# A change to a kernel

A Trainium2 kernel in raw Bass. Each change is traced through the code before it is run; then its result is given, and at the end why.

## The inputs

From the reference program:

~~~python
kernel_name = 'mk_flamingo_gated_d1_seqx_r4_84fd6c'
~~~

The reference program's inputs, by name, type and shape:

~~~text
x: float32 [4, 1024, 256]
ctx_768: float32 [4, 77, 192]
g_xattn: float32 [1]
g_ffn: float32 [1]
L0_xattn_ln1_g: float32 [256]
L0_xattn_ln1_b: float32 [256]
L0_xattn_ln2_g: float32 [192]
L0_xattn_ln2_b: float32 [192]
L0_xattn_Wq: float32 [256, 256]
L0_xattn_bq: float32 [256]
L0_xattn_Wk: float32 [192, 256]
L0_xattn_bk: float32 [256]
L0_xattn_Wv: float32 [192, 256]
L0_xattn_bv: float32 [256]
L0_xattn_Wo: float32 [256, 256]
L0_xattn_bo: float32 [256]
L0_ffn_gate_w: float32 [256, 8]
L0_ffn_gate_b: float32 [8]
L0_ffn_w1: float32 [8, 256, 1024]
L0_ffn_b1: float32 [8, 1024]
L0_ffn_w2: float32 [8, 1024, 256]
L0_ffn_b2: float32 [8, 256]
~~~

## The kernel

This version passes the check below. Parts that the changes do not touch are left out, as marked.

~~~python
import concourse.bass as bass
from concourse import mybir
from contextlib import ExitStack
def gated_attention_and_routed_experts(
    nc, x, ctx_768, g_xattn, g_ffn, ln1_g, ln1_b, ln2_g, ln2_b, Wq, bq, Wk, bk, Wv, bv, Wo, bo,
    gate_w, gate_b, w1, b1, w2, b2, out,
):
    F32, F16, I32, U32 = mybir.dt.float32, mybir.dt.float16, mybir.dt.int32, mybir.dt.uint32
    U8 = mybir.dt.uint8
    ALU = mybir.AluOpType
    ACT = mybir.ActivationFunctionType
    AX = mybir.AxisListType
    ds = bass.ds
    P = 128
    B, L, D = x.shape
    _, LC, DC = ctx_768.shape
    E, _, H = w1.shape
    KO = 2
    T = L // P
    NT = B * T
    ND = D // P
    NH = H // P
# ... lines 23 to 25 left out
    S = (KO * N + E * (P - 1)) // P
# ... lines 27 to 31 left out
    EB = 2
# ... lines 33 to 44 left out
    with ExitStack() as ctx:
        def sb(name, shape, dt=F32):
            return ctx.enter_context(nc.sbuf_tensor(name, shape, dt))
        def sem(name):
            return ctx.enter_context(nc.semaphore(name))
        hid = ctx.enter_context(nc.psum_tensor("hid", [P, 2 * H], F32))
        bank = [hid[:, i * 512:(i + 1) * 512] for i in range(4)]
        bank += [ctx.enter_context(nc.psum_tensor(f"bank{i}", [P, 512], F32)) for i in range(4, 8)]
        w1h = sb("w1h", [P, E * ND * H], F16)
        w1l = sb("w1l", [P, E * ND * H], F16)
        w2h = sb("w2h", [P, E * NH * D], F16)
        w2l = sb("w2l", [P, E * NH * D], F16)
# ... lines 57 to 66 left out
        xTh = [carve(2 * ND * P, F16) for _ in range(2)]
        hb = carve(NH * P)
        hh, hl = [carve(NH * P, F16)], [carve(NH * P, F16)]
        assert off[0] <= RAW
        hh.append(carve(NH * P, F16))
        hl.append(carve(NH * P, F16))
# ... lines 73 to 83 left out
        ident = sb("ident", [P, P])
        ones = sb("ones", [P, P])
        ones16 = sb("ones16", [P, P], F16)
        before16 = sb("before16", [P, P], F16)
        ident16 = sb("ident16", [P, P], F16)
# ... lines 89 to 106 left out
        sc = w2l[:, (E - EB) * NH * D:E * NH * D].bitcast(F32)
# ... lines 108 to 115 left out
        sc1 = w2h[:, (E - EB) * NH * D:E * NH * D].bitcast(F32)
        WqT = sc1[:, 0:ND * D].rearrange("p (c d) -> p c d", c=ND)
        WoT = sc1[:, ND * D:2 * ND * D].rearrange("p (c d) -> p c d", c=ND)
        assert soff[0] <= EB * NH * D // 2
        sc2 = w1l[:, (E - EB) * ND * H:E * ND * H].bitcast(F32)
# ... lines 121 to 123 left out
        sc3 = w1h[:, (E - EB) * ND * H:E * ND * H].bitcast(F32)
# ... lines 125 to 128 left out
        ln2r = sc3[:, so:so + 2 * DC].rearrange("p (c d) -> p c d", c=2)
        so += 2 * DC
        bor = sc3[:, so:so + DX]
        so += DX
        b1row = sc3[0:E * NH, so:so + P]
        assert so + P <= EB * ND * H // 2
        def parked(w, e):
            return w[:, e * ND * H:(e + 2) * ND * H].bitcast(F32)
        raw_1 = [r[:, 0:ND * H] for r in raw] + [parked(w, e) for e in (E - 2 * EB, E - EB) for w in (w1h, w2h)]
        raw_2 = [r[:, ND * H:] for r in raw] + [parked(w, e) for e in (E - 2 * EB, E - EB) for w in (w1l, w2l)]
        raw_of = [0, 1, 2, 3, 4, 5, 0, 1]
        raw_turn = [1, 1, 1, 1, 1, 1, 2, 2]
        junk = [((w1l, e), (w2l, e)) for e in range(4)] + [((w1l, 3), (w2l, 3)), ((w2h, 3), (w2l, 3)),
                                                          ((w1l, 5), (w2l, 5)), ((w1l, 6), (w1l, 7))]
        uq = sb("uq", [P, ND])
        st2 = sb("st2", [P, B, 6])
        mv2 = sb("mv2", [P, B, 2])
        rs2 = sb("rs2", [P, B])
        KQ = [sb(f"KQ{c}", [P, B, LX]) for c in range(ND)]
        cst = sb("cst", [P, NC])
        VO = sb("VO", [P, B * DX])
        adr = VO[96:97, 0:E * NA].bitcast(I32).rearrange("p (e n) -> p e n", e=E)
        xb = [sb(f"xb{i}", [P, T, DX]) for i in range(2)]
        xext = sb("xext", [P, T, XW])
# ... lines 153 to 158 stand in the diff
        rs = [sb(f"rs{b}", [P, T]) for b in range(2)]
        nms = sb("nms", [P, T])
        prT = [sb(f"prT{i}", [P, P]) for i in range(2)]
        psum_p = sb("psum_p", [P, T])
        rsum = sb("rsum", [P, T])
        lg = sb("lg", [P, T, E])
        lgd = sb("lgd", [P, T, E])
        ex = sb("ex", [P, T, E])
        mx = sb("mx", [P, T, 8])
        ix = sb("ix", [P, T, 8], U32)
        ixf = sb("ixf", [P, KO, T])
        oh = sb("oh", [P, KO, T, E])
        msk = sb("msk", [P, T, E])
        msk16 = sb("msk16", [P, T, E], F16)
        gs = sb("gs", [P, T])
        gr = sb("gr", [P, T])
        ge = sb("ge", [P, T, E])
        macc = sb("macc", [P, E], F16)
        msum = sb("msum", [P, E])
        ohp = sb("ohp", [P, KO * T, E])
        lp = sb("lp", [P, KO * T])
        dest = sb("dest", [P, KO * T], I32)
        ssq = sb("ssq", [P, E, 3])
# ... lines 182 to 187 left out
        scl = sb("scl", [P, E, 2])
# ... lines 189 to 210 left out
        pad_c16 = sb("pad_c16", [P, 2, E], F16)
# ... lines 212 to 284 left out
        s_t1 = sem("s_t1")
        s_xT = sem("s_xT")
        s_sc = sem("s_sc")
        s_si = sem("s_si")
# ... lines 289 to 311 left out
        s_gr = sem("s_gr")
        s_gtg = sem("s_gtg")
        s_ge = sem("s_ge")
        s_gx = sem("s_gx")
        s_outd = sem("s_outd")
        s_pos = sem("s_pos")
        s_ohp = sem("s_ohp")
        s_lp = sem("s_lp")
        s_msum = sem("s_msum")
        s_macc = sem("s_macc")
        s_ssq = sem("s_ssq")
        s_nrm = sem("s_nrm")
        s_nrmc = sem("s_nrmc")
        s_bnd = sem("s_bnd")
        s_bnd2 = sem("s_bnd2")
        s_msb = sem("s_msb")
        s_sclr = sem("s_sclr")
        s_scl = sem("s_scl")
        s_hi1 = sem("s_hi1")
        s_lo = sem("s_lo")
        s_lo1 = sem("s_lo1")
        s_gg = sem("s_gg")
        s_inve = sem("s_inve")
        s_b1e = sem("s_b1e")
# ... lines 336 to 341 stand in the diff
        g_mm1 = sem("g_mm1")
        g_tb = sem("g_tb")
        g_hb = sem("g_hb")
        g_hh = sem("g_hh")
        g_hl = sem("g_hl")
        g_mm2 = sem("g_mm2")
        g_y1 = sem("g_y1")
        g_q = sem("g_q")
        g_y2 = sem("g_y2")
        g_out = sem("g_out")
        s_raw = [sem(f"s_raw{k}") for k in range(6)]
        g_xg = [sem(f"g_xg{u}") for u in range(U)]
        def tile_tokens(ap, b):
            return ap[ds(b * L, L), :].rearrange("(p i) d -> p i d", p=P)
        x_rows = x.rearrange("b l d -> (b l) d")
        out_rows = out.rearrange("b l d -> (b l) d")
        w1_v = w1.rearrange("e (c p) h -> p (e c) h", p=P)
        w2_v = w2.rearrange("e (c p) d -> p (e c) d", p=P)
        def turned(b, i):
            return bank[i % 2 if b < NB else 7][:, 0:ND * P]
        def scored(b, i):
            return bank[2 + i % 2 if b < NB else 6][:, 0:LX]
        def prob_T(b, i):
            return bank[4 if b < NB else 6][0:LC, 0:P]
        def attended(b, i):
            return bank[5 + i % 2 if b < NB else 7][:, 0:DX]
        vo_bank = [0, 1, 4, 5]
        placed = bank[7][:, 0:T * E].rearrange("p (t e) -> p t e", t=T)
        counted = bank[7][:, 0:E]
        turned_row = bank[7][0:1, P:2 * P]
# ... lines 372 to 377 stand in the diff
            return [(b, s - AT[b]) for b in range(NB, B) if 0 <= s - AT[b] <= 14]
        def round_of(s):
            for b in range(B):
                if s < FULL[b]:
                    return b
            return B
        def slots_of(r):
            return slice(FULL[r - 1] if r else 0, FULL[r] if r < B else S)
        block = ctx.enter_context(nc.Block())
        @block.sync
        def _(sp):
            def row(ap, n):
                return ap.rearrange("(a n) -> a n", a=1).to_broadcast([P, n])
            sp.dma_start(ctx_s[0:LC, :, :], ctx_768.rearrange("b l d -> l b d")).then_inc(s_ctx, 16)
            sp.dma_start(ln2r[:, 0, :], row(ln2_g, DC)).then_inc(s_ctx, 16)
            sp.dma_start(ln2r[:, 1, :], row(ln2_b, DC)).then_inc(s_ctx, 16)
            for j, g in enumerate((g_xattn, g_ffn)):
                sp.dma_start(gates_in[:, j:j + 1], row(g, 1)).then_inc(s_small, 16)
            sp.dma_start(bor[:, 0:D], row(bo, D)).then_inc(s_small, 16)
            sp.dma_start(gbr[:], row(gate_b, E)).then_inc(s_small, 16)
            with nc.allow_non_contiguous_dma(reason="columns of small vectors"):
                for dst, src in ((ln1c[:, 0:ND], ln1_g), (ln1c[:, ND:2 * ND], ln1_b), (bqc[:], bq),
                                 (bkc[:], bk), (bvc[:], bv), (boc[:], bo)):
                    sp.dma_start(dst, src.rearrange("(c p) -> p c", p=P)).then_inc(s_small, 16)
            sp.dma_start(b1row, b1.rearrange("e (c p) -> (e c) p", p=P)).then_inc(s_b1, 16)
            def load_x(b):
                sp.dma_start(xb[b % 2][:, :, 0:D], tile_tokens(x_rows, b)).then_inc(s_x[b % 2], 16)
            def load_expert(e):
                k = raw_of[e]
                sp.dma_start(raw_1[k].rearrange("p (c h) -> p c h", c=ND), w1_v[:, ds(e * ND, ND), :]).then_inc(s_raw[k], 16)
                sp.dma_start(raw_2[k].rearrange("p (c h) -> p c h", c=NH), w2_v[:, ds(e * NH, NH), :]).then_inc(s_raw[k], 16)
            def store_x1(b):
                sp.wait_ge(s_x1, (b + 1) * T)
                if b:
                    sp.wait_ge(s_outd, b * 16)
                sp.dma_start(tile_tokens(out_rows, b), xb[b % 2][:, :, 0:D]).then_inc(s_outd, 16)
            def next_x(b):
                sp.wait_ge(s_outd, (b + 1) * 16)
                sp.wait_ge(s_x16l, (b + 1) * T)
# ... lines 417 to 423 left out
            sp.wait_ge(s_tok, 1)
            sp.dma_start(xs[E * N:E * N + P, :], xext[:, 0, :]).then_inc(s_zst, 16)
            sp.wait_ge(s_voc, B)
            sp.wait_ge(s_cc, 1)
            load_expert(4)
            load_expert(5)
            sp.wait_ge(s_lo, 1)
            load_expert(6)
            sp.wait_ge(s_lo, 2)
            load_expert(7)
            store_x1(0)
            next_x(0)
            store_x1(1)
            def load_rows(s):
                r = round_of(s)
                sp.wait_ge(s_tab, 3 * (r + 1))
                sp.wait_ge(s_scat, min(r + 1, B) * KO * T * 16)
                if r == B:
                    sp.wait_ge(s_pads, 2 * E * 16)
                    sp.wait_ge(s_zst, 16)
                if s >= U:
                    sp.wait_ge(g_T, s - U + 1)
                    sp.wait_ge(g_q, s - U + 1)
                    sp.wait_ge(g_ix, s - U + 1)
                row = sp.value_load(row_tab[0:1, s:s + 1], min_val=0, max_val=E * N)
                sp.dma_start(xg[s % U], xs[ds(row, P), :]).then_inc(g_xg[s % U], 16)
# ... lines 450 to 456 stand in the diff
                load_rows(s)
                if s == U + 1:
                    next_x(1)
                if s == AT[2] + 14:
                    store_x1(2)
                if s == AT[3] + 14:
                    store_x1(3)
            sp.wait_ge(s_outd, B * 16)
            sp.wait_ge(g_out, S * 16)
        @block.gpsimd
        def _(pool):
            g = nc.gpsimd
            g.memset(xext[:, 0, :], 0.0).then_inc(s_turn, 1)
            g.memset(ident[:], 0.0).then_inc(s_const, 1)
            g.memset(ones[:], 1.0).then_inc(s_const, 1)
            g.memset(incl[:], 1.0).then_inc(s_const, 1)
            g.memset(ones16[:], 1.0).then_inc(s_const, 1)
            g.memset(neghalf[:], -0.5).then_inc(s_const, 1)
            g.memset(half[:], 0.5).then_inc(s_const, 1)
            g.memset(macc[:], 0.0).then_inc(s_const, 1)
            g.iota(iota_e[:], [[1, E]], base=0, channel_multiplier=0,
                   allow_small_or_imprecise_dtypes=True).then_inc(s_const, 1)
            g.iota(rows_e[:], [[N, E]], base=0, channel_multiplier=0,
# ... lines 480 to 492 left out
            g.affine_select(out=ident[:], in_=ident[:], compare_op=ALU.not_equal, fill=1.0, base=0,
# ... lines 494 to 620 left out
        def _(act):
# ... lines 622 to 627 left out
            for c in range(ND):
                act.wait_ge(s_wqT, c + 1)
                a.copy(WqT[:, c, :], bank[4 + c][:, 0:D]).then_inc(s_wqTc, 1)
            for c in range(ND):
                act.wait_ge(s_woT, c + 1)
                a.copy(WoT[:, c, :], bank[c][:, 0:D]).then_inc(s_woTc, 1)
            act.wait_ge(s_small, 16 * 10)
            a.activation(tg[:], gates_in[:], ACT.Tanh).then_inc(s_tanh, 1)
            a.mul(ln1s[:], ln1c[:, 0:ND], SCALE).then_inc(s_ln1, 1)
            act.wait_ge(s_ln1, 1)
            for b in range(B):
                act.wait_ge(s_x2T, b + 1)
                a.copy(x2T[0][:, b * LC:(b + 1) * LC], bank[(b + 2) % 4][:, 0:LC])
                a.copy(x2T[1][0:DC2, b * LC:(b + 1) * LC], bank[(b + 2) % 4][0:DC2, P:P + LC]).then_inc(s_x2Tc, 1)
            def square(e, j):
                k = raw_of[e]
                if j == 0:
                    act.wait_ge(s_raw[k], raw_turn[e] * 32)
                    if e >= E - EB:
                        act.wait_ge(s_lo, e - 2)
# ... lines 648 to 650 left out
                a.activation(w[:, ds(n * ND * H, ND * H)], (raw_1, raw_2)[j][k], ACT.Square, accum_out=ssq[:, e, j:j + 1])
                if j == 1:
                    if e == 0:
                        act.wait_ge(s_b1c, 1)
                    a.activation(bsq[:, ds(e * NH, NH)], b1raw[:, ds(e * NH, NH)], ACT.Square, accum_out=ssq[:, e, 2:3]).then_inc(s_ssq, 1)
            def hi_part(e, j):
                k = raw_of[e]
                act.wait_ge(s_scl, e // 2 + 1)
                if (e, j) == (3, 1):
                    act.wait_ge(s_ssq, 6)
                if e >= E - 2 * EB:
                    act.wait_ge(s_lo, (3 if e < E - EB else 5) + j)
                wh, src = ((w1h, raw_1[k]), (w2h, raw_2[k]))[j]
                a.activation(wh[:, ds(e * ND * H, ND * H)], src, ACT.Copy,
                             scale=scl[:, e, j:j + 1]).then_inc(s_hi1, 1)
# ... lines 666 to 669 left out
            a.copy(b1raw[:], bank[6][:, 0:E * NH]).then_inc(s_b1c, 1)
# ... lines 671 to 675 left out
            for c in range(ND):
                act.wait_ge(s_kq, c + 1)
                a.activation(KQ[c][:, :, 0:LC], bank[4 + c][:, 0:NC].rearrange("p (b n) -> p b n", b=B), ACT.Copy,
                             scale=ln1s[:, c:c + 1]).then_inc(s_kqc, 1)
            square(1, 0)
            square(1, 1)
            act.wait_ge(s_cp, 1)
            a.mul(cst[:], bank[6][:, 0:NC], SCALE).then_inc(s_cc, 1)
            square(2, 0)
            def rows_copy(b, i):
                act.wait_ge(s_t1, b * T + i + 1)
                if b * T + i >= 2:
                    act.wait_ge(s_sc, b * T + i - 1)
                a.copy(xT[i % 2][:], turned(b, i).rearrange("p (c t) -> p c t", c=ND)).then_inc(s_xT, 1)
            def softmax_exp(b, i):
                act.wait_ge(s_nm, b * T + i + 1)
                a.activation(pr[i % 4][:], pr[i % 4][:], ACT.Exp, bias=nms[:, i:i + 1],
                             accum_out=psum_p[:, i:i + 1]).then_inc(s_pr, 1)
            def prob_copy(b, i):
                act.wait_ge(s_p2, b * T + i + 1)
                if b * T + i >= 2:
                    act.wait_ge(s_o, b * T + i - 1)
                a.copy(prT[i % 2][0:LC, :], prob_T(b, i)).then_inc(s_prT, 1)
            def high_rows(b, first, last):
                act.wait_ge(s_xn, b * T + last)
                if b:
                    act.wait_ge(s_scat, b * KO * T * 16)
# ... lines 703 to 708 stand in the diff
            for k in range(T + 2):
                if k < T:
                    rows_copy(0, k)
                if 1 <= k <= T:
                    softmax_exp(0, k - 1)
                if k >= 2:
                    prob_copy(0, k - 2)
                if k in (0, 1):
                    hi_part(0, k)
                if k in (2, 3):
                    hi_part(1, k - 2)
                if k == 4:
                    square(2, 1)
                if k in (5, 6):
                    square(3, k - 5)
# ... lines 724 to 731 stand in the diff
            square(5, 1)
            hi_part(3, 1)
            for k in range(T + 2):
                if k < T:
                    rows_copy(1, k)
                if 1 <= k <= T:
                    softmax_exp(1, k - 1)
                if k >= 2:
                    prob_copy(1, k - 2)
                if k == 0:
                    high_rows(0, 0, T)
                if k in (1, 2):
                    hi_part(4, k - 1)
                if k == 3:
                    square(6, 0)
                if k == 4:
                    square(6, 1)
                    hi_part(5, 0)
                if k == 5:
# ... lines 751 to 758 stand in the diff
            for i in range(T // 2):
# ... lines 760 to 766 stand in the diff
                for b, j in attention_steps(s):
                    for i in tile_at(j - 3):
                        softmax_exp(b, i)
                    if j == 12:
                        gate_exp(b)
            def attention_mid(s):
                for b, j in attention_steps(s):
                    for i in tile_at(j - 2):
                        rows_copy(b, i)
                    if j in (13, 14):
                        high_rows(b, 4 * (j - 13), 4 * (j - 12))
            def rows_T(s):
                act.wait_ge(g_T, s + 1)
                if s >= 2:
                    act.wait_ge(g_mm1, NHB * (s - 1))
                a.copy(xTh[s % 2], turned_x).then_inc(g_xT, 1)
            def h_bias(s):
                act.wait_ge(s_tab, 3 * (round_of(s) + 1))
                e = act.value_load(exp_tab[0:1, s:s + 1], min_val=0, max_val=E - 1)
                for c in range(NH):
                    if c % 2 == 0:
                        act.wait_ge(g_mm1, NHB * s + c // 2 + 1)
                    if s and c % (NH // 2) == 0:
                        act.wait_ge(g_hl, 2 * s - 1 + 2 * c // NH)
                    a.activation(hb[:, c * P:(c + 1) * P], bank[c // 2][:, (2 * (c % 2) + 1) * P:2 * (c % 2 + 1) * P],
                                 ACT.Identity, bias=b1s[:, ds(e * NH + c, 1)]).then_inc(g_tb, 1)
            def h_hi(s):
                for j in range(2):
                    act.wait_ge(g_hb, 2 * s + j + 1)
                    if s >= 2:
                        act.wait_ge(g_mm2, s - 1)
                    half = slice(j * H // 2, (j + 1) * H // 2)
                    a.activation(hh[s % 2][:, half], hb[:, half], ACT.Relu).then_inc(g_hh, 1)
            def y_scale(s):
                act.wait_ge(g_mm2, s + 1)
                act.wait_ge(g_q, s + 1)
                if s >= 2:
                    act.wait_ge(g_y2, s - 1)
                a.activation(y1[s % 2], summed, ACT.Copy, scale=q[s % U][:, 0:1]).then_inc(g_y1, 1)
            rows_T(0)
            rows_T(1)
# ... lines 808 to 814 stand in the diff
                    rows_T(s + 2)
                if s + 1 < S:
                    h_bias(s + 1)
                    h_hi(s + 1)
                attention_mid(s)
                y_scale(s)
        @block.vector
        def _(dve):
            v = nc.vector
            dve.wait_ge(s_ctx, 48)
            for b in range(B):
                v.bn_stats(st2[0:LC, b, :], ctx_s[0:LC, b, :]).then_inc(s_st2, 1)
            dve.wait_ge(s_st2, B)
            for b in range(B):
                ins = v.bn_aggr(mv2[0:LC, b, :], st2[0:LC, b, :])
            ins.then_inc(s_mv2, 1)
            dve.wait_ge(s_mv2, 1)
            dve.wait_ge(s_const, 16)
            v.tensor_scalar(rs2[0:LC, :], mv2[0:LC, :, 1], EPS, None, ALU.add).then_inc(s_mv2, 1)
            dve.wait_ge(s_rs2, 1)
            for b in range(B):
                v.tensor_scalar(ctx_s[0:LC, b, :], ctx_s[0:LC, b, :], mv2[0:LC, b, 0:1], rs2[0:LC, b:b + 1],
                                ALU.subtract, ALU.mult).then_inc(s_x2, 1)
            dve.wait_ge(s_x2, B)
# ... lines 839 to 844 left out
                dve.wait_ge(s_nrm, p + 1)
                if p:
                    dve.wait_ge(s_bnd, 2 * p)
                v.tensor_copy(nrm[:].rearrange("p e k -> p (e k)"), bank[7 if p else 3][:, 0:6]).then_inc(s_nrmc, 1)
            def scales(p):
                e = slice(2 * p, 2 * p + 2)
                dve.wait_ge(s_pow, p + 1)
                v.scalar_tensor_tensor(bnd[:, :, 0], nrm[:, :, 0], float(D) ** 0.5, nrm[:, :, 2], ALU.mult,
                                       ALU.add).then_inc(s_bnd, 1)
                v.tensor_copy(bnd[:, :, 1], nrm[:, :, 1]).then_inc(s_bnd, 1)
                dve.wait_ge(s_bnd, 2 * p + 2)
                v.tensor_scalar(sclr[:], bnd[:], 1e-15, None, ALU.max).then_inc(s_bnd2, 1)
                dve.wait_ge(s_bnd2, p + 1)
                v.tensor_scalar(bnd2[:], sclr[:].bitcast(I32), 0x7F800000, None, ALU.bitwise_and).then_inc(s_msb, 1)
                dve.wait_ge(s_msb, p + 1)
                v.reciprocal(sclr[:], bnd2[:].bitcast(F32)).then_inc(s_sclr, 1)
                dve.wait_ge(s_sclr, p + 1)
                v.tensor_scalar(scl[:, e, 0], sclr[:, :, 0], 2.0 ** 14, None, ALU.mult)
                v.tensor_scalar(scl[:, e, 1], sclr[:, :, 1], 2.0 ** 13, None, ALU.mult).then_inc(s_scl, 1)
                dve.wait_ge(s_scl, p + 1)
                v.tensor_tensor(gg[:, e], scl[:, e, 0], scl[:, e, 1], ALU.mult).then_inc(s_gg, 1)
                b1_e = b1s[:, 2 * p * NH:2 * (p + 1) * NH].rearrange("p (e c) -> p e c", e=2)
                v.tensor_tensor(b1_e, b1_e, scl[:, e, 0:1].to_broadcast([P, 2, NH]), ALU.mult).then_inc(s_b1e, 1)
                dve.wait_ge(s_gg, p + 1)
# ... lines 869 to 879 stand in the diff
            def lo_parts(e):
                lo_part(e, 0)
                lo_part(e, 1)
            def stats_1(b, first, last):
                if first == 0:
                    dve.wait_ge(s_x[b % 2], (b // 2 + 1) * 16)
                for i in range(first, last):
                    v.bn_stats(st[b % 2][:, i, :], xb[b % 2][:, i, 0:D]).then_inc(s_st, 1)
            def mean_1(b):
                dve.wait_ge(s_st, (b + 1) * T)
                v.memset(tick[:], 0)
                for i in range(T):
                    v.bn_aggr(mv[b % 2][:, i, :], st[b % 2][:, i, :]).then_inc(s_mv, 1)
                dve.wait_ge(s_mv, (b + 1) * T)
                v.tensor_scalar(vv[b % 2][:], mv[b % 2][:, :, 1], 1.0 + EPS, EPS * EPS, ALU.mult, ALU.add).then_inc(s_vv, 1)
            stats_1(0, 0, T)
            mean_1(0)
            dve.wait_ge(s_small, 16 * 10)
            dve.wait_ge(s_u, 1)
            v.tensor_tensor(uq[:], bank[7][:, 0:ND], bqc[:], ALU.add).then_inc(s_uc, 1)
            v.scalar_tensor_tensor(gw_s[:], bank[7][:, 8:8 + E].rearrange("p (a e) -> p a e", a=1).to_broadcast([P, ND, E]),
                                   -1.0 / D, gw_s[:], ALU.mult, ALU.add).then_inc(s_gwc, 1)
            dve.wait_ge(s_gwc, 1)
            for c in range(ND):
# ... lines 904 to 1045 left out
            def score_in(b, i):
                dve.wait_ge(s_sc, b * T + i + 1)
# ... lines 1048 to 1053 left out
                v.scalar_tensor_tensor(pr[i % 4][:], o[:, 0:LC], rs[b % 2][:, i:i + 1], cst[:, ds(b * LC, LC)], ALU.mult, ALU.add)
                v.tensor_copy(xb[b % 2][:, i, D:DX], o[:, LC:LX]).then_inc(s_si, 1)
                dve.wait_ge(s_si, b * T + i + 1)
# ... lines 1057 to 1147 left out
                    dve.wait_ge(s_scat, b * KO * T * 16)
                v.scalar_tensor_tensor(dest[:], ixf[:].rearrange("p k t -> p (k t)"), float(N), lp[:], ALU.mult,
                                       ALU.add).then_inc(s_dest, 1)
                dve.wait_ge(s_msum, b + 1)
                v.tensor_tensor(macc[:], macc[:], msum[:], ALU.add).then_inc(s_macc, 1)
            def tile_of(b, k):
                for i in tile_at(k - 4):
                    row_sums(b, i, i + 1)
                    residual(b, i)
                for i in tile_at(k - 5):
                    stats_2(b, i, i + 1)
                for i in tile_at(k - 1):
                    score_in(b, i)
            for k in range(T + 5):
                tile_of(0, k)
                if k in (1, 2):
                    lo_part(0, k - 1)
                if k in (3, 5):
                    lo_part(1, k // 2 - 1)
                if k == 9:
                    scales_start(1)
                if k == 10:
                    scales(1)
            mean_2(0)
# ... lines 1172 to 1178 stand in the diff
            lo_part(3, 0)
            scales_start(2)
            lo_part(3, 1)
            for k in range(T + 5):
                tile_of(1, k)
                if k == 1:
                    scales(2)
                    low_rows(0, 0, T)
                if k in (2, 3):
                    lo_part(4, k - 2)
                if k == 4:
                    counts_1(0)
                if k in (5, 6):
                    lo_part(5, k - 5)
                if k == 6:
                    counts_2()
                if k == 8:
                    tables(0)
                if k == 9:
                    scales_start(3)
                if k == 10:
                    scales(3)
            mean_2(1)
            lo_part(6, 0)
# ... lines 1203 to 1207 left out
            lo_part(7, 0)
            gates(1)
            places(1)
            lo_part(6, 1)
# ... lines 1212 to 1263 left out
            def gate(s, e):
                if s >= U:
                    dve.wait_ge(g_y2, s - U + 1)
                dve.wait_ge(g_xg[s % U], (s // U + 1) * 16)
                v.tensor_tensor(q[s % U][:], xg[s % U][:, ds(e + GC, 1)].to_broadcast([P, 2]), inv[:, ds(2 * e, 2)], ALU.mult).then_inc(g_q, 1)
            def h_sum(s):
                for j in range(2):
                    dve.wait_ge(g_tb, NH * s + (j + 1) * NH // 2)
                    main = hid[:, j * H:(j + 1) * H].rearrange("p (c k t) -> p c k t", k=2, t=P)[:, :, 0, :]
                    part = hb[:, j * H // 2:(j + 1) * H // 2].rearrange("p (c t) -> p c t", t=P)
                    v.tensor_tensor(part, main, part, ALU.add).then_inc(g_hb, 1)
            def h_low(s):
                for j in range(2):
                    dve.wait_ge(g_hh, 2 * s + j + 1)
                    half = slice(j * H // 2, (j + 1) * H // 2)
                    if s >= 2:
                        dve.wait_ge(g_mm2, s - 1)
                    v.scalar_tensor_tensor(hl[s % 2][:, half], hb[:, half], 0.0, hh[s % 2][:, half],
                                           ALU.max, ALU.subtract).then_inc(g_hl, 1)
            def y_sum(s, e):
                dve.wait_ge(g_y1, s + 1)
                if s >= 3:
                    dve.wait_ge(g_out, (s - 2) * 16)
                v.scalar_tensor_tensor(y2[s % 3], b2s[:, ds(e * D, D)], q[s % U][:, 1:2], y1[s % 2], ALU.mult,
# ... lines 1288 to 1295 stand in the diff
            h_low(0)
            dve.wait_ge(s_b2, 16)
            for s in range(S):
                attention_start(s)
                if s + 2 < S:
                    e[s + 2] = expert_of(s + 2)
                    gate(s + 2, e[s + 2])
                if s + 1 < S:
                    h_sum(s + 1)
                attention_mid(s)
                if s + 1 < S:
                    h_low(s + 1)
                y_sum(s, e[s])
                attention_end(s)
        @block.tensor
        def _(pe):
            t = nc.tensor
            pe.wait_ge(s_const, 5)
            def warm(n):
                for _ in range(n):
                    t.matmul(bank[3], ones16[:], ones16[:].rearrange("p (a n) -> p a n", a=1).to_broadcast([P, 4, P]),
                             start=True, stop=True)
            warm(20)
            pe.wait_ge(s_cst2, 4)
            pe.wait_ge(s_w, 16 * 7)
            for c in range(ND):
                for dc in range(ND):
                    mm = t.transpose(bank[4 + c][:, dc * P:(dc + 1) * P], Wq_s[:, dc, c * P:(c + 1) * P], ident[:])
                mm.then_inc(s_wqT, 1)
            for c in range(ND):
                for kc in range(ND):
                    mm = t.transpose(bank[c][:, kc * P:(kc + 1) * P], Wo_s[:, kc, c * P:(c + 1) * P], ident[:])
# ... lines 1328 to 1330 left out
            for b in range(B):
                if b == 2:
                    pe.wait_ge(s_woTc, ND)
                t.transpose(bank[(b + 2) % 4][:, 0:LC], ctx_s[0:LC, b, 0:P], ident[0:LC, 0:LC])
                t.transpose(bank[(b + 2) % 4][0:DC2, P:P + LC], ctx_s[0:LC, b, P:DC], ident[0:LC, 0:LC]).then_inc(s_x2T, 1)
            pe.wait_ge(s_x2Tc, B)
            for dst, W_s, done in ((0, Wk_s, s_kt), (2, Wv_s, s_vt)):
                if dst:
                    pe.wait_ge(s_b1, 16)
                    t.transpose(bank[6][:, 0:E * NH], b1row, ident[0:E * NH, 0:E * NH]).then_inc(s_b1T, 1)
# ... lines 1341 to 1391 left out
                for ec in range(ND):
                    mm = t.matmul(bank[vo_bank[b]][0:LC, 0:DX], VT[ec][:, b * LC:(b + 1) * LC], Wo_s[:, ec, :],
                                  start=ec == 0, stop=ec == ND - 1)
                mm.then_inc(s_vo, 1)
            pe.wait_ge(s_cc, 1)
            pe.wait_ge(s_voc, B)
            pe.wait_ge(s_kmc, ND)
            pe.wait_ge(s_nrmc, 1)
            def count(r):
                pe.wait_ge(s_macc, r + 1)
                pe.wait_ge(s_nrmc, 4 if r else 3)
                if r:
                    pe.wait_ge(s_tab, 3 * r)
                t.matmul(counted, ones16[:], macc[:], start=True, stop=True).then_inc(s_cnt, 1)
            def turn_table(r):
                pe.wait_ge(s_row, r + 1)
                t.matmul(turned_row, slot_row[:, 0:1], ident[:], start=True, stop=True).then_inc(s_rowT, 1)
            def rank_pads():
                pe.wait_ge(s_padc, 1)
                o = ranked
                t.matmul(o, before16[:], pad_c16[:], start=True, stop=False)
                t.matmul(o[:, 1:2, :], ones16[:], pad_c16[:, 0:1, :], start=False, stop=True).then_inc(s_rank, 1)
            def turn(b, i):
                pe.wait_ge(s_x[b % 2], (b // 2 + 1) * 16)
# ... lines 1416 to 1421 stand in the diff
                    pe.wait_ge(s_tab, 3 * b - 2)
                else:
                    pe.wait_ge(s_x1, b * T + i - 1)
                for c in range(ND):
                    mm = t.transpose(turned(b, i)[:, c * P:(c + 1) * P], xb[b % 2][:, i, c * P:(c + 1) * P], ident[:])
                mm.then_inc(s_t1, 1)
            def scores(b, i):
                pe.wait_ge(s_xT, b * T + i + 1)
                if b < NB:
                    if b * T + i >= 2:
                        pe.wait_ge(s_si, b * T + i - 1)
                elif b * T + i > NB * T:
                    pe.wait_ge(s_prT, b * T + i)
                else:
                    pe.wait_ge(s_x1, b * T)
                o = scored(b, i)
                for c in range(ND):
                    mm = t.matmul(o, xT[i % 2][:, c, :], KQ[c][:, b, :], start=c == 0, stop=c == ND - 1)
                mm.then_inc(s_sc, 1)
            def turn_prob(b, i):
                pe.wait_ge(s_pr, b * T + i + 1)
                if b < NB and b * T + i:
                    pe.wait_ge(s_prT, b * T + i)
                t.transpose(prob_T(b, i), pr[i % 4][:], ident[:]).then_inc(s_p2, 1)
            def attend(b, i):
                pe.wait_ge(s_prT, b * T + i + 1)
                if b < NB:
                    if b * T + i >= 2:
                        pe.wait_ge(s_x1, b * T + i - 1)
                    else:
                        pe.wait_ge(s_vob, 1)
                else:
# ... lines 1454 to 1459 stand in the diff
                pe.wait_ge(s_nrmc, (2, 4, 4, 4)[b])
                if b:
                    pe.wait_ge(s_macc, b)
                    pe.wait_ge(s_tab, 3 * b - 2)
                t.matmul(placed, before16[:], msk16[:], start=True, stop=False)
                for j in range(1, T):
                    t.matmul(placed[:, j:T, :], ones16[:], msk16[:, 0:T - j, :], start=False, stop=False)
                t.matmul(placed, ones16[:], macc[:].rearrange("p (a e) -> p a e", a=1).to_broadcast([P, T, E]),
                         start=False, stop=True).then_inc(s_pos, 1)
            def tile_of(b, k):
                for i in tile_at(k):
                    turn(b, i)
                for i in tile_at(k - 1):
                    scores(b, i)
                for i in tile_at(k - 2):
                    turn_prob(b, i)
                for i in tile_at(k - 3):
                    attend(b, i)
            for k in range(T + 3):
# ... lines 1479 to 1484 stand in the diff
                if k == 0:
                    pe.wait_ge(s_ohp, 2)
                    norms(2)
                if k == 2:
                    count(0)
                if k == 6:
                    turn_table(0)
# ... lines 1492 to 1497 stand in the diff
                    for i in tile_at(j - 3):
                        turn_prob(b, i)
                    for i in tile_at(j - 2):
                        turn(b, i)
            def attention_end(s):
                for b, j in attention_steps(s):
                    for i in tile_at(j - 2):
                        scores(b, i)
                    for i in tile_at(j - 3):
                        attend(b, i)
                    if j == 12:
                        position(b)
                for r in range(1, B):
                    if s == CNT[r]:
                        count(r)
                    if s == CNT[r] + 2:
                        turn_table(r)
                if s == CNT[3] + 5:
                    turn_table(B)
                if s == CNT[3] + 7:
                    rank_pads()
            w_b = [w[:].bitcast(U8) for w in (w1h, w1l, w2h, w2l)]
            at_row = {}
# ... lines 1521 to 1526 left out
            def load_adr(s, first):
                regs = [pe.alloc_register(f"adr{s}_{first + n}") for n in range(2 * NH)]
                pe.reg_load(regs, adr.rearrange("p e n -> p (e n)")[:, ds(at_row[s] + first, 2 * NH)])
                for n, r in enumerate(regs):
                    adr_of[s, first + n] = r
            def part(k, s, n):
# ... lines 1533 to 1536 left out
                return w_b[k][:, ds(val - lo, size)].bitcast(F16)
            def turn_rows(s):
# ... lines 1539 to 1542 left out
                x16 = xg[s % U][:, 0:D].bitcast(F16)
# ... lines 1544 to 1570 left out
            def output(s):
                if s:
                    pe.wait_ge(g_y1, s)
                o = summed
                for c in range(NH):
                    if c % (NH // 2) == 0:
                        pe.wait_ge(g_hl, 2 * s + 1 + 2 * c // NH)
                    if s + 2 < S:
                        if c == 2:
                            load_adr(s + 2, 0)
                        if c == NH - 1:
                            load_adr(s + 2, 2 * NH)
                    wh, wl = (part(2 + k, s, 4 * NH + 2 * c + k) for k in range(2))
                    hs = slice(c * P, (c + 1) * P)
                    t.matmul(o, hh[s % 2][:, hs], wh, start=c == 0, stop=False)
                    t.matmul(o, hh[s % 2][:, hs], wl, start=False, stop=False)
                    mm = t.matmul(o, hl[s % 2][:, hs], wh, start=False, stop=c == NH - 1)
                mm.then_inc(g_mm2, 1)
            pe.wait_ge(s_x1, NB * T)
            pe.wait_ge(s_adr, 4)
            load_at(0)
            load_at(1)
            load_adr(0, 0)
            load_adr(0, 2 * NH)
# ... lines 1595 to 1606 stand in the diff
                    hidden(s + 1)
                else:
                    load_adr(s, 4 * NH)
                attention_mid(s)
                output(s)
                attention_end(s)
_INS = ['x', 'ctx_768', 'g_xattn', 'g_ffn', 'L0_xattn_ln1_g', 'L0_xattn_ln1_b', 'L0_xattn_ln2_g', 'L0_xattn_ln2_b',
        'L0_xattn_Wq', 'L0_xattn_bq', 'L0_xattn_Wk', 'L0_xattn_bk', 'L0_xattn_Wv', 'L0_xattn_bv', 'L0_xattn_Wo',
        'L0_xattn_bo', 'L0_ffn_gate_w', 'L0_ffn_gate_b', 'L0_ffn_w1', 'L0_ffn_b1', 'L0_ffn_w2', 'L0_ffn_b2']
_OUTS = [((4, 1024, 256), 'float32')]
def kernel(**inputs):
    import numpy as _np
    import concourse.bacc as _bacc
    from concourse import mybir as _mybir
    from concourse.bass_utils import run_bass_kernel_spmd as _run
    nc = _bacc.Bacc("TRN2", target_bir_lowering=False, num_devices=1)
    arrays, args = {}, []
    for name in _INS:
        a = _np.ascontiguousarray(inputs[name])
        arrays[f"in_{name}_dram"] = a
        args.append(nc.dram_tensor(f"in_{name}_dram", a.shape, _mybir.dt.from_np(a.dtype), kind="ExternalInput").ap())
    for i, (shape, dtype) in enumerate(_OUTS):
        dt = _mybir.dt.from_np(_np.dtype(dtype))
        args.append(nc.dram_tensor(f"out_{i}_dram", shape, dt, kind="ExternalOutput").ap())
# ... lines 1631 to 1634 left out
~~~

## The check

Each version is built for the chip and then run in the instruction-level simulator with its race detector on. The run must end, and the outputs must be finite and agree with the reference within bounds. A version can fail by a data race, a semaphore race, a deadlock, NaN or inf, wrong values, a read of memory that it has not written, or a refusal by the build. The simulator fills memory that was never written with NaN and refuses most reads of bytes that still belong to an earlier tile.

## Change 1, to the kernel above

~~~diff
--- before.py
+++ after.py
@@ -153,6 +153,9 @@
         pr = [sb(f"pr{i}", [P, LC]) for i in range(4)]
         xe16 = xext[:, :, 0:D].bitcast(F16)
         xT = [sb(f"xT{i}", [P, ND, P]) for i in range(2)]
+        diag = xT[0][:, 0, :]
+        minus16 = xT[1][:, 0, 0:P // 2].bitcast(F16)
+        by_pe = (2, E - 1)
         st = [sb(f"st{b}", [P, T, 6]) for b in range(2)]
         mv = [sb(f"mv{b}", [P, T, 2]) for b in range(2)]
         vv = [sb(f"vv{b}", [P, T]) for b in range(2)]
@@ -336,6 +339,9 @@
         s_pow = sem("s_pow")
         s_pn = sem("s_pn")
         s_nmr = sem("s_nmr")
+        s_diag = sem("s_diag")
+        s_rest = sem("s_rest")
+        s_restc = sem("s_restc")
         g_ix = sem("g_ix")
         g_T = sem("g_T")
         g_xT = sem("g_xT")
@@ -372,6 +378,10 @@
         ranked = bank[7][:, 2 * P:2 * P + 2 * E].rearrange("p (j e) -> p j e", j=2)
         turned_x = bank[5][:, 0:ND * P].bitcast(F16)
         summed = bank[4][:, 0:D]
+        def hi_turn(e, j):
+            if e < E - EB:
+                return 2 * e + j + 1
+            return 2 * (E - EB) + ((1, 4), (2, 3))[e - (E - EB)][j]
         def tile_at(j):
             return [j] if 0 <= j < T else []
         def attention_steps(s):
@@ -450,7 +460,8 @@
             sp.wait_ge(s_lo1, 1)
             for s in range(U):
                 load_rows(s)
-            sp.wait_ge(s_lo, E)
+            sp.wait_ge(s_lo, E - 1)
+            sp.wait_ge(s_rest, 8)
             sp.dma_start(b2s, b2.rearrange("e d -> (e d)").rearrange("(a n) -> a n", a=1).to_broadcast([P, E * D])
                          ).then_inc(s_b2, 16)
             for s in range(U, S):
@@ -703,6 +714,17 @@
                 else:
                     act.wait_ge(s_zst, 16)
                 a.copy(xe16[:, first:last, 0:D], xb[b % 2][:, first:last, 0:D]).then_inc(s_x16h, last - first)
+            def lo_tools(b):
+                e = by_pe[b]
+                act.wait_ge(s_sc, (b + 1) * T)
+                act.wait_ge(s_scl, e // 2 + 1)
+                a.activation(diag, ident[:], ACT.Copy, scale=scl[:, e, 1:2]).then_inc(s_diag, 1)
+                a.mul(minus16, ident[:], -1.0).then_inc(s_diag, 1)
+            def lo_copy(b):
+                e = by_pe[b]
+                for j in range(4):
+                    act.wait_ge(s_rest, 4 * b + j + 1)
+                    a.copy(w2l[:, ds(e * NH * D + j * 512, 512)], bank[j]).then_inc(s_restc, 1)
             def gate_exp(b):
                 act.wait_ge(s_lgd, b + 1)
                 a.activation(ex[:], lgd[:], ACT.Exp).then_inc(s_ex, 1)
@@ -724,8 +746,10 @@
                 if k == 9:
                     hi_part(2, 0)
             hi_part(2, 1)
+            lo_tools(0)
             square(4, 0)
             square(4, 1)
+            lo_copy(0)
             hi_part(3, 0)
             gate_exp(0)
             square(5, 0)
@@ -751,8 +775,10 @@
                     hi_part(5, 1)
                 if k in (6, 7):
                     square(7, k - 6)
+            lo_tools(1)
             hi_part(6, 0)
             hi_part(7, 0)
+            hi_part(7, 1)
             hi_part(6, 1)
             act.wait_ge(s_nmr, 1)
             act.wait_ge(s_outd, 2 * 16)
@@ -760,7 +786,7 @@
                 x = xb[1][:, i, 0:D]
                 a.activation(x, x, ACT.Identity, scale=rs[1][:, i:i + 1], bias=nmr[:, i:i + 1]).then_inc(s_xn, 1)
             gate_exp(1)
-            hi_part(7, 1)
+            lo_copy(1)
             high_rows(1, 0, T)
             act.wait_ge(s_lo1, 1)
             def attention_start(s):
@@ -808,7 +834,6 @@
             act.wait_ge(s_lo, E - 1)
             h_bias(0)
             h_hi(0)
-            act.wait_ge(s_lo, E)
             for s in range(S):
                 attention_start(s)
                 if s + 2 < S:
@@ -869,11 +894,13 @@
                 v.reciprocal(inv[:].rearrange("p (e k) -> p e k", k=2)[:, e, 0], gg[:, e]).then_inc(s_inve, 1)
             def lo_part(e, j):
                 wh, wl, src = ((w1h, w1l, raw_1[raw_of[e]]), (w2h, w2l, raw_2[raw_of[e]]))[j]
-                dve.wait_ge(s_hi1, 2 * e + j + 1 if e < E - EB else 2 * (E - EB) + EB * j + e - (E - EB) + 1)
+                dve.wait_ge(s_hi1, hi_turn(e, j))
+                if (e, j) == (4, 0):
+                    dve.wait_ge(s_rest, 4)
                 n = ND * H
                 ins = v.scalar_tensor_tensor(wl[:, ds(e * n, n)], src, scl[:, e, j:j + 1],
                                              wh[:, ds(e * n, n)], ALU.mult, ALU.subtract)
-                if j == 1:
+                if j == 1 or e == by_pe[0]:
                     ins.then_inc(s_lo, 1)
                 elif e >= E - EB:
                     ins.then_inc(s_lo1, 1)
@@ -1172,7 +1199,6 @@
             lo_part(2, 0)
             choose_1(0)
             choose_2(0)
-            lo_part(2, 1)
             gates(0)
             places(0)
             rows_norm_2(0, T // 2, T)
@@ -1288,8 +1314,6 @@
                                        ALU.add).then_inc(g_y2, 1)
             dve.wait_ge(s_lo, E - 1)
             h_sum(0)
-            lo_part(E - 1, 1)
-            dve.wait_ge(s_lo, E)
             e = {0: expert_of(0), 1: expert_of(1)}
             gate(0, e[0])
             gate(1, e[1])
@@ -1416,6 +1440,8 @@
                 if b < NB:
                     if b * T + i >= 2:
                         pe.wait_ge(s_xT, b * T + i - 1)
+                    if (b, i) == (1, 0):
+                        pe.wait_ge(s_restc, 4)
                 elif i == 0:
                     pe.wait_ge(s_nrmc, 4)
                     pe.wait_ge(s_ohp, 2 * b)
@@ -1454,6 +1480,19 @@
                     pe.wait_ge(s_xT, b * T + min(i + 2, T))
                 t.matmul(attended(b, i), prT[i % 2][0:LC, :], VO[0:LC, ds(b * DX, DX)], start=True,
                          stop=True).then_inc(s_o, 1)
+            def lo_raw(b):
+                e = by_pe[b]
+                pe.wait_ge(s_xT, (b + 1) * T)
+                pe.wait_ge(s_si, (b + 1) * T)
+                pe.wait_ge(s_diag, 2 * b + 2)
+                for j in range(4):
+                    t.matmul(bank[j], diag, raw_2[raw_of[e]][:, j * 512:(j + 1) * 512], start=True, stop=False)
+            def lo_rest(b):
+                e = by_pe[b]
+                pe.wait_ge(s_hi1, hi_turn(e, 1))
+                for j in range(4):
+                    t.matmul(bank[j], minus16, w2h[:, ds(e * NH * D + j * 512, 512)], start=False,
+                             stop=True).then_inc(s_rest, 1)
             def position(b):
                 pe.wait_ge(s_m16, b + 1)
                 pe.wait_ge(s_x1, (b + 1) * T)
@@ -1479,6 +1518,8 @@
                 tile_of(0, k)
                 if k == 8:
                     norms(1)
+            lo_raw(0)
+            lo_rest(0)
             position(0)
             for k in range(T + 3):
                 tile_of(1, k)
@@ -1492,6 +1533,8 @@
                 if k == 8:
                     pe.wait_ge(s_tab, 1)
                     norms(3)
+            lo_raw(1)
+            lo_rest(1)
             position(1)
             def attention_mid(s):
                 for b, j in attention_steps(s):
@@ -1595,12 +1638,13 @@
             turn_rows(0)
             turn_rows(1)
             pe.wait_ge(s_lo1, EB)
+            pe.wait_ge(s_restc, 8)
             hidden(0)
             load_adr(1, 0)
             load_adr(1, 2 * NH)
             for s in range(S):
                 if s == 1:
-                    pe.wait_ge(s_lo, E)
+                    pe.wait_ge(s_lo, E - 1)
                 if s + 2 < S:
                     turn_rows(s + 2)
                 if s + 1 < S:
~~~

### Trace

1. The hunks in order.
 - Names: `diag` = xT[0][:,0,:] (fp32 [P,128]), `minus16` = xT[1][:,0,0:64] as fp16 [P,128], `by_pe = (2, 7)`.
 - Semaphores `s_diag`, `s_rest`, `s_restc`. Function `hi_turn`.
 - SP: the b2s load waits s_lo >= 7 and s_rest >= 8 instead of s_lo >= 8.
 - ACT: `lo_tools`, `lo_copy` (banks 0-3 into w2l of expert e); hi_part order becomes (6,0),(7,0),(7,1),(6,1); one s_lo >= E wait removed.
 - DVE: `lo_part` waits hi_turn, (4,0) also waits s_rest >= 4, and e == 2 always increments s_lo; lo_part(2,1) and lo_part(7,1) removed.
 - PE: turn(1,0) waits s_restc >= 4; `lo_raw`, `lo_rest` added after each tile loop; s_restc >= 8 before hidden(0); s_lo >= 7 at s == 1.

2. Order of s_hi1. ACT issues hi_part (0,0),(0,1),(1,0),(1,1),(2,0),(2,1),(3,0),(3,1),(4,0),(4,1),(5,0),(5,1), which are counts 1 to 12. Then (6,0)=13, (7,0)=14, (7,1)=15, (6,1)=16. hi_turn gives e=6: 12+1=13 and 12+4=16; e=7: 12+2=14 and 12+3=15. These agree. e=2, j=1 gives 6, also right.

3. Count of s_lo. Before, j == 1 of each expert gave 8 in total. Now e=2 gives one at (2,0), and (7,1) gives none, so the total is 7: experts 0,1,2,3,4,5,6. The DVE order is lo_part(0,1)→1, (1,1)→2, (2,0)→3, (3,1)→4, (4,1)→5, (5,1)→6, (6,1)→7. (6,1) comes after (7,0) on DVE. The waits at E-1=7 are reachable.

4. What do the low waits on s_lo protect? SP loads expert 6 after s_lo >= 1 into raw[0] and expert 7 after s_lo >= 2 into raw[1]; experts 0 and 1 are unaffected. ACT `square(e,0)` for e >= 6 waits s_lo >= e-2: e=6 → 4, e=7 → 5. Junk for 6 is (w1l,5),(w2l,5) and for 7 is (w1l,6),(w1l,7). Raw parks: index 4 is (w1h/w1l, experts 4-5), index 5 is (w2h/w2l, experts 4-5), 6 is (w1h/w1l, experts 6-7), 7 is (w2h/w2l, 6-7). With raw = four own slots plus four parked the total would be 8, but `s_raw` has range(6) and raw_of reaches 5, so raw holds two own buffers: raw_1[2] = parked(w1h,4), [3] = parked(w2h,4), [4] = parked(w1h,6), [5] = parked(w2h,6); raw_2 likewise with w1l and w2l. Thus expert 2's raw is w1h/w1l of 4-5, expert 3's w2h/w2l of 4-5, expert 4's w1h/w1l of 6-7, and expert 5's w2h/w2l of 6-7.

5. Who overwrites raw_2[2] = w1l of experts 4-5, read by lo_raw(0)? The DVE writers are lo_part(4,0) and lo_part(5,0). ACT's hi_part(4,0) writes w1h of expert 4, which is raw_1[2], read by hi_part(2,0), square(2,0) and lo_part(2,0). Its wait is s_lo >= 3+j = 3, and (2,0) gives 3. hi_part(4,1) writes w2h[4] = raw_1[3] and waits s_lo >= 4, after (3,1); closed. hi_part(5,·) waits the same.

6. Junk writes by squares. The visible table gives junk by entry (e; j): 0-3: (w1l,e),(w2l,e) for e in 0..3; index 4: (w1l,3),(w2l,3); index 5: (w2h,3),(w2l,3); 6: (w1l,5),(w2l,5); 7: (w1l,6),(w1l,7). square(2,1) junks w2l[2] at k==4 of loop 0, before hi_part(2,1), whose s_hi1 count 6 lo_rest(0) awaits, and lo_copy(0) waits for s_rest in turn. square(4,*) junks w1l[3], w2l[3], not w2l[2]. square(6,0) junks w1l[5], which is in raw_2[2]. Its wait is s_lo >= 4. Is lo_raw(0) complete? On ACT, square(6,0) comes after lo_copy(0), which waits s_rest >= 4. Closed. square(6,1) writes w2l[5], raw_2[3], read by lo_part(3,1); s_lo >= 4 closes it. square(7,*) junks w1l[6], w1l[7] = raw_2[4], expert 4's; s_lo >= 5 is (4,1). Closed.

7. Expert 7's raw_2: raw_of[7]=1, raw[1][:, ND*H:]. The raw tail hosts xg, xTh, hb, hh, hl or b2s via carve. Formerly lo_part(7,1) read it on DVE right after h_sum(0), and hb carve stands before `assert off[0] <= RAW`; so the early carvings fit one region. Now PE reads it at lo_raw(1), after loop 1 and before every turn_rows and hidden, so it is earlier than before. rows loads `xg` by SP wait s_lo1 >= 1, the count after lo_part(6,0) or (7,0): that first frees raw_1[0]. s_lo1 increments for e >= 6, j=0: 2 in all, unchanged. hh[1]/hl[1] are carved later. hh[1] is first written in h_hi(1), after g_mm1 of hidden(1), on PE after lo_rest(1). hl[1] follows hh. Both closed whatever the region. hb and hh[0] are behind hidden(0), also after lo_rest(1).
 The last reader of raw_2[1] on ACT is hi_part(7,1), which precedes h_bias(0) in order, and lo_rest waits for its completion. Closed.

8. Expert 7's w2h and w2l[7]. w2h[6..7] = raw_1[5], expert 5's; hi_part(7,1) now waits s_lo >= 5+1 = 6, (5,1). Closed. w2l[7] is written by lo_copy(1). w2l[6..7] = raw_2[5], read by lo_part(5,1) → s_lo 6, already awaited by ACT. hi_part(7,0) waits s_lo >= 5.
 hi_part(7,*) waits s_scl >= 4; scales(3) is at k==10 of DVE's loop 1. Ahead of it on DVE stands the new wait s_rest >= 4 of lo_part(4,0).

9. Deadlock question, first turn. DVE after loop 0: mean_2(0), lo_part(2,0), choices, gates(0), places(0), rows_norm, lo_part(3,0), scales_start(2), lo_part(3,1), loop 1. PE: lo_raw(0) waits s_xT >= 8, s_si >= 8, s_diag >= 2. ACT gives s_diag after hi_part(2,1), s_sc >= 8 and s_scl >= 2 (scales(1) at DVE k==10). PE lo_rest waits s_hi1 >= 6. ACT then does square(4,*), lo_copy(0), hi_part(3,0), gate_exp(0), square(5), hi_part(3,1). square(4,0) waits raw expert 4, loaded by SP after s_voc and s_cc; no cycle. DVE's gates(0) needs gate_exp(0), after lo_copy(0), after PE's lo_rest(0), which needs nothing later of DVE. position(0) on PE needs s_m16, from DVE choice. hi_part(3,1) waits s_ssq >= 6, squares 0..5, by then issued. scales_start(2) needs norms(2) on PE at k==0 of loop 1 after tile_of(1,0), whose turn(1,0) needs s_restc >= 4: ACT done. The wait for s_ohp >= 2 is from places(0). Fine. lo_part(4,0) waits s_rest >= 4: met.

10. Second turn. ACT lo_tools(1) waits s_sc >= 16, s_scl >= 4; it stands after loop 1, in which DVE reaches k=10. DVE's scales_start(3) waits s_nrm 4 from norms(3) in PE's loop, needing s_ssq 8 from square(7,1) in ACT's loop at k=7. Fine. PE lo_raw(1) waits s_diag >= 4; lo_rest(1) waits s_hi1 >= 15. ACT before that waits s_lo >= 5 and >= 6, from DVE loop 1. hi_part(6,1) then needs s_lo >= 3 or 6: for e=6, 5+1=6. Then s_nmr and s_outd >= 32, gate_exp(1), lo_copy(1). s_outd >= 32 needs store_x1(1), needs s_x1 >= 16, from DVE loop 1. position(1) after lo_rest(1) needs s_m16. DVE gates(1) needs gate_exp(1) before lo_copy(1). lo_part(6,1) waits hi1 >= 16, given before. No cycle.

11. PSUM banks 0-3, first turn. Before lo_raw(0): turned uses 0,1 (ACT read, s_xT >= 8), scored 2,3 (DVE read up to s_si). s_si is on the second read in `score_in`, the first precedes it in DVE's FIFO. After: turn(1,0) waits s_restc >= 4, and PE order holds scores behind. lo_rest's increments per bank j, each copied alone; PE then writes bank j+1 while ACT reads j: different banks. norms use bank 3 for p=0 and 7 later; `norms(1..)` use 7. warm is over.

12. Second turn: banks 0-3 are `hid`, four banks. hidden(0) waits s_restc >= 8. position(1) uses bank 7. turn_rows(0) uses bank 5 `turned_x`. vo_bank 4,5 were finished earlier. Who else uses 0-3 in the dynamic phase? For b >= NB banks 6,7. Closed.

13. xT aliasing. lo_tools(0) writes xT[0], xT[1] after s_sc >= 8, when scores(0,7) finished reading. rows_copy(1,0) rewrites xT[0] by ACT: its waits are s_t1 >= 9, and s_sc >= 7. s_t1 9 comes from turn(1,0) after lo_rest(0) on PE; completion in order, so the reads of diag and minus16 are done. Write of diag after rows_copy's write of xT on ACT: same-engine WAW, with s_sc in between, produced through s_xT. Closed. Next, rows_copy(2,0) after lo_tools(1): s_t1 >= 17 from turn(2,0), after lo_rest(1). Closed.

14. Operand rules and numerics. lo_raw: fp32 lhsT diag [128,128] and fp32 raw [128,512]; output 512 fp32, one bank, NH*D = 2048 from four j, matching ND*H = 2048 and four `hid` banks. raw_2 bitcast is fp32. diag is scale × identity, scale a power of two (`0x7F800000` mask, reciprocal, × 2^13). Does an fp32 matmul preserve the product? A diagonal times raw, other terms zero; the kernel transposes fp32 by ident likewise with plain matmul in turn_table. Scale is exact, and then fp16 × -1 gives -wh exactly. The sum scale*w - wh rounds in fp32, exact. Mixing fp32 and fp16 matmuls in one accumulation group: both write fp32. start=True in lo_raw across four banks, then start=False: each bank its own zero region, nothing opens there in between. Both quadrant sets are 128 partitions.

15. Layouts. w2l slice offset e*NH*D + j*512 equals DVE's e*n. The copy converts fp32 to fp16. diag's scale column is scl[:, e, 1:2]: is it uniform over partitions? out[m,n] = diag[m,m]·raw[m,n], using partition m's scale, so uniformity is not even needed. scl[2] and scl[7] persist.
 b1 or gg: unchanged.

16. w2l aliasing: sc = w2l experts 6-7 scratch, dead by then. w2l[2] readers: output() on PE. Does PE see lo_copy(0), lo_copy(1)? s_restc >= 8 before hidden(0). w1l[7] is under s_lo1 >= 2. w1/w2 of others: hidden(0) could pick any expert; output(0) runs in s == 0, and the s_lo >= E-1 wait applies only at s == 1. What orders w2l[6] (lo_part(6,1), s_lo 7) before output(0)? output waits g_hl >= 1 from DVE h_low(0), which follows lo_part(6,1) and `dve.wait_ge(s_lo, E - 1)` on DVE. ACT waits it too before h_bias(0). Ordered. w2h[7] is behind s_restc. w1h in hidden(0): s_lo1 >= 2 follows hi_part (6,0) and (7,0).

17. Other orderings once carried by s_lo >= E on DVE, ACT: b2s overlaps raw regions; its readers of raw were DVE lo parts and ACT. s_rest >= 8 proves lo_raw(1) done and s_hi1 15; s_lo 7 proves 16. For raw_2[0], (6,1). Closed. b2s and `xT`? no alias. SP waits b2s after load_rows(U) with s_rest; no cycle, since attention on PE does not need b2s before.
 At ACT, loss of s_lo >= E before y_scale: y1 or rows_T(2) may alias raw. y1's carve is unseen, but y_scale follows g_mm2 of PE, itself after lo_rest(1). xTh writes: rows_T(0), now and before preceded by s_lo1 and g_T; g_T comes from PE after lo_rest(1). DVE's q/y2: gate(0) writes q; y2 after g_y1. hb, hl as above.

18. Weighing. Counts, banks, raw reuse and ordering all close. The riskiest access is lo_raw(0)'s read of raw_2[2], which lies in w1l of experts 4-5; `dve.wait_ge(s_rest, 4)` in lo_part (4,0) plus lo_copy(0)'s wait before square(6,0) close it. Remaining doubt lies in left-out DVE and ACT lines. The forecast is a pass.

Verdict before the run: it passes the check (chance of passing: 77 in 100).

### Result

The version passed the check. It also gave the right result on a Trainium2 chip.

## Why change 1 passed

A near version failed with a data race:

~~~text
PsumBankConflict: PSUM bank conflict (core 0): Activation READ(hid) and the earlier PE WRITE(hid) both use PSUM bank 0, partitions 0-31, and nothing orders them: the earlier instruction is PE instruction #148 and engine Activation is only synchronized with PE instructions through #134.
Prior Instruction I-13689 :  PE Matmult out=[dt.float32@hid_set+128:[[2048, 128], [1, 128]]] in=[dt.float32@ident_set:[[128, 128], [1, 128]], dt.float32@xb1_set+128:[[2112, 128], [1, 128]]] start_tensor_calc=True stop_tensor_calc=True is_transpose=True tile_size=(128, 128) tile_position=(0, 0)  update:S[s_t1]++1
[cut]
~~~

From that version to this one:

~~~diff
--- before.py
+++ after.py
@@ -1441,4 +1441,6 @@
                     if b * T + i >= 2:
                         pe.wait_ge(s_xT, b * T + i - 1)
+                    if (b, i) == (1, 0):
+                        pe.wait_ge(s_restc, 4)
                 elif i == 0:
                     pe.wait_ge(s_nrmc, 4)
~~~

The easiest place to break it is PSUM bank 0 at the join between expert 2's remainder and the second batch. `lo_rest(0)` leaves sums in banks 0 to 3, and ACT drains them with `a.copy(w2l[:, ds(e * NH * D + j * 512, 512)], bank[j])`. The next attention work on PE is `turn(1, 0)`, which transposes `xb[1]` into bank 0. With T = 8, its older wait is `s_xT` >= 7. ACT met that count in the first batch, so it says nothing about `lo_copy(0)`.

The line that holds is `pe.wait_ge(s_restc, 4)`: the fourth increment follows the copy of bank 3, and ACT is FIFO. The near version lacks only this line. Its message names an Activation read of `hid`, bank 0, and PE instruction #148, a transpose of `xb1_set+128` that raises `s_t1`, which is `turn(1, 0)` with c = 1. Activation was synchronized with PE only through #134. The message does not name the read; `lo_copy(0)` with j = 0 is likely. Because PE runs matmuls in program order, the one wait also holds back the later `turn` and `scores` writes. The Trainium skill's PSUM page gives the rule: two engines on one bank and quadrant must be ordered, whatever the columns. In the second round `pe.wait_ge(s_restc, 8)` before `hidden(0)` does the same job.

The trace in hindsight. The forecast was right. Step 11 decided it: it set `turn(1, 0)` against the copies and closed the pair with `s_restc >= 4`; step 12 did so for `hidden(0)`. Step 18 ranked the raw read in `w1l` as riskiest, though the near run broke on bank 0.

Step 17 is false in "SP waits b2s after load_rows(U)": the wait follows `for s in range(U)`, whose last call is `load_rows(U - 1)`. Its conclusion stands. Step 4 first numbers the parked slots 4 to 7, which is false; it then corrects itself to 2 to 5, and the later steps use the right ones.

Steps 6, 7 and 11 leaned on left-out lines (the use of `junk`, the carving, part of `score_in`). Step 14 left open whether the fp32 diagonal product is accurate enough and whether fp32 and fp16 matmuls can share a group; the simulator's values and the chip result settle both for these inputs.

To carry over. When new matmul results borrow PSUM banks between two phases, check that the next phase's first PE write to each bank waits for the copy that drains it, since an older wait on the same engine may already be met.
